# A change to a kernel

A Trainium2 kernel in raw Bass. Each change is traced through the code before it is run; then its result is given, and at the end why.

## The inputs

From the reference program:

~~~python
kernel_name = 'mk_gps_d2_gnn_r16_c71a63'
~~~

The reference program's inputs, by name, type and shape:

~~~text
x: float32 [625, 512]
src: int32 [20000]
dst: int32 [20000]
edge_weight: float32 [20000]
L0_gnn_weight: float32 [512, 512]
L0_mix_Wq: float32 [512, 512]
L0_mix_bq: float32 [512]
L0_mix_Wk: float32 [512, 512]
L0_mix_bk: float32 [512]
L0_mix_Wv: float32 [512, 512]
L0_mix_bv: float32 [512]
L0_mix_Wp: float32 [512, 512]
L0_mix_bp: float32 [512]
L0_ffn_ln1_g: float32 [512]
L0_ffn_ln1_b: float32 [512]
L0_ffn_Wq: float32 [512, 512]
L0_ffn_bq: float32 [512]
L0_ffn_Wk: float32 [512, 512]
L0_ffn_bk: float32 [512]
L0_ffn_Wv: float32 [512, 512]
L0_ffn_bv: float32 [512]
L0_ffn_Wo: float32 [512, 512]
L0_ffn_bo: float32 [512]
L0_ffn_gate_W: float32 [512, 8]
L0_ffn_gate_b: float32 [8]
L0_ffn_W1: float32 [8, 512, 2048]
L0_ffn_b1: float32 [8, 2048]
L0_ffn_W2: float32 [8, 2048, 512]
L0_ffn_b2: float32 [8, 512]
L1_gnn_Wq: float32 [2, 512, 512]
L1_gnn_bq: float32 [2, 512]
L1_gnn_Wk: float32 [2, 512, 512]
L1_gnn_Wv: float32 [2, 512, 512]
L1_gnn_Wo: float32 [2, 512, 512]
L1_gnn_bo: float32 [2, 512]
L1_gnn_W1: float32 [2, 128, 512]
L1_gnn_b1: float32 [2, 128]
L1_gnn_W2: float32 [2, 512, 128]
L1_gnn_b2: float32 [2, 512]
L1_gnn_g1: float32 [2, 512]
L1_gnn_beta1: float32 [2, 512]
L1_gnn_g2: float32 [2, 512]
L1_gnn_beta2: float32 [2, 512]
L1_gnn_ln_g: float32 [512]
L1_gnn_ln_b: float32 [512]
L1_mix_qkv_weight: float32 [1536, 512]
L1_mix_proj_weight: float32 [512, 512]
L1_mix_proj_bias: float32 [512]
L1_ffn_Wg: float32 [512, 8]
L1_ffn_W1: float32 [8, 512, 128]
L1_ffn_b1: float32 [8, 128]
L1_ffn_W2: float32 [8, 128, 512]
L1_ffn_b2: float32 [8, 512]
~~~

## The kernel

This version passes the check below. Parts that the changes do not touch are left out, as marked.

~~~python
from contextlib import ExitStack
import concourse.bass as bass
from concourse import mybir
F32 = mybir.dt.float32
BF16 = mybir.dt.bfloat16
FP16 = mybir.dt.float16
I32 = mybir.dt.int32
U32 = mybir.dt.uint32
F32R = mybir.dt.float32r
ALU = mybir.AluOpType
ACT = mybir.ActivationFunctionType
AX = mybir.AxisListType.X
N = 625
D = 512
P = 128
KC = D // P
NC = 5
NP = N // NC
# ... lines 19 to 22 left out
EX = 8
FF = 2048
FC = FF // P
# ... lines 26 to 29 left out
HD = 64
PAIRS = D // (2 * HD)
ASCALE = HD ** -0.5
HALF = [(0, 312), (312, 313)]
EVEN = [(0, 312), (312, 314)]
WIDE = [(0, 512), (512, 113)]
WMIN = 64
NO_EDGE = 1.0e30
EPS = 1e-5
COLS = {}
# ... lines 40 to 44 left out
    COLS[_name] = (_n, _w)
    _n += _w
NCOL = _n
ROWS = {n: i for i, n in enumerate(
# ... lines 49 to 63 left out
FIRST = {}
COUNT = {s: k for s, k, _ in STAGES}
# ... lines 66 to 70 left out
def build(nc, ins, out):
    ctx = ExitStack()
    with ctx:
        def sem(name):
            return ctx.enter_context(nc.semaphore(name))
        def sb(name, shape, dt=F32):
            return ctx.enter_context(nc.sbuf_tensor(name, shape, dt))
        xres = sb("xres", [NP, NC, D])
        cnt_adj = sb("cnt_adj", [NP, NC, N])
        ident = sb("ident", [P, P])
        cols = sb("cols", [P, NCOL])
        rows = sb("rows", [NP, len(ROWS), D])
        gate_b = sb("gate_b", [NP, EX])
        onesf = sb("onesf", [P, P])
# ... lines 85 to 91 left out
        small = sb("small", [P, 688])
        idx = sb("idx", [NP, NC], U32)
        bounds = sb("bounds", [1, 2, EX], I32)
        tiles = sb("tiles", [1, 3, EX], I32)
        AR = 8192 + 30901
        with nc.sbuf_tensor("one_dst", [NP, GT, 3, P], F32R) as one_dst_r, \
                nc.sbuf_tensor("one_src", [NP, GT, N + 1], F32R) as one_src_r:
            pass
        arena = sb("arena", [P, AR])
        def at(off, p, *dims):
            n = 1
            for d in dims:
                n *= d
            v = arena[0:p, off:off + n]
            if len(dims) == 2:
                return v.rearrange("p (a b) -> p a b", b=dims[1])
            if len(dims) == 3:
                return v.rearrange("p (a b c) -> p a b c", b=dims[1], c=dims[2])
            return v
        o_ring = 8192
        o_T = o_ring + 2 * KC * D
        o_N = o_T + 3 * KC * N
        o_A = o_N + 3 * NC * D
        o_M = o_A + 8500
# ... lines 116 to 124 stand in the diff
            n = 1
            for d in dims:
                n *= d
            w = n if dt in (F32, I32) else (n + 1) // 2
            v = arena[0:p, oa[0]:oa[0] + w]
            oa[0] += w
            assert oa[0] <= o_M
            if dt != F32:
                v = v.bitcast(dt)[:, 0:n]
            if len(dims) == 2:
                return v.rearrange("p (a b) -> p a b", b=dims[1])
            if len(dims) == 3:
                return v.rearrange("p (a b c) -> p a b c", b=dims[1], c=dims[2])
            return v
        srci, dsti = take(NP, ET, dt=I32), take(NP, ET, dt=I32)
        wgt = take(NP, ET)
        srcf, dstf, dstr = take(NP, ET), take(NP, ET), take(NP, NC, ET)
        wpart = take(NP, 2, ET)
        ind, ind2 = take(NP, NC, ET), take(NP, NC, ET)
        iota_src, iota_dst = take(NP, N + 1, dt=FP16), take(NP, NP + 1, dt=BF16)
        zero_bf = take(NP, P, dt=BF16)
        zero_rows_sb = take(TT, D)
# ... lines 147 to 160 stand in the diff
        mz = take(NP, 2, 8)
        Q2 = at(o_N + NC * D, P, KC, N)
        N4 = at(o_M, NP, NC, D)
        hid = at(o_A, P, N)
        GN = at(o_A + 3000, NP, NC, D)
        EW1 = [at(0, P, KC, FF), at(o_ring + 8192, P, KC, FF)]
        EW2 = [at(o_ring, P, FC, D), at(o_ring + 16384, P, FC, D)]
        o_E = o_ring + 3 * 8192
        xs = at(o_E, TT, D)
        xsT = at(o_E + 1024, P, KC, TT)
        hT = at(o_E + 1280, P, FC, TT)
        hs = at(o_E + 2304, P, FF // 2)
        ys = at(o_E + 3328, P, D // 2)
        eb2 = [at(o_E + 3584 + i * D // 2, P, D // 2) for i in range(2)]
        assert o_E + 3584 + D <= AR
        yg = at(o_N, NP, NC, D)
# ... lines 177 to 183 left out
        psum = ctx.enter_context(nc.psum_tensor("psum", [P, 8 * 512], F32))
        def bank(b, p, w, off=0):
            return psum[0:p, 512 * b + off:512 * b + off + w]
        xs_dram = nc.dram_tensor("token_rows", [(MAXT + 2) * TT, D], F32, kind="Internal").ap()
        ys_dram = nc.dram_tensor("expert_rows", [MAXT * TT, D], F32, kind="Internal").ap()
        unit_full, freed_a, freed_v = sem("unit_full"), sem("freed_a"), sem("freed_v")
        ld_edges, ld_x, ld_const = sem("ld_edges"), sem("ld_x"), sem("ld_const")
        ld_ring = [sem(f"ld_ring{i}") for i in range(2)]
        ld_ff = sem("ld_ff")
        consts = sem("consts")
        dve, actc = sem("dve"), sem("actc")
        ln_var, ln_sd, ln_out = sem("ln_var"), sem("ln_sd"), sem("ln_out")
        bn_var, bn_sd, bn_out = sem("bn_var"), sem("bn_sd"), sem("bn_out")
        range_full, range_ready, chunk_ind = sem("range_full"), sem("range_ready"), sem("chunk_ind")
        hot_ready = [sem(f"hot_ready{c}") for c in range(NC)]
        hot_free = [sem(f"hot_free{c}") for c in range(NC)]
        hot_plain = [sem(f"hot_plain{c}") for c in range(NC)]
        hot_scaled = [sem(f"hot_scaled{c}") for c in range(NC)]
        adj_full, adj_out = sem("adj_full"), sem("adj_out")
# ... lines 203 to 214 stand in the diff
        M = {n: sem(f"moe_{n}") for n in (
            "first0", "first1", "second0", "second1", "xs", "xsT", "xsTv", "h", "hs", "hT", "ha", "y", "yv",
            "st", "done")}
        p_top, pb_l = sem("p_top"), sem("pb_l")
        gl_in, gl_out = sem("gl_in"), sem("gl_out")
        h_in, h_g = sem("h_in"), sem("h_g")
        l1w, b2w = sem("l1w"), sem("b2w")
        x_done, stored = sem("x_done"), sem("stored")
        def full(eng, stage, i):
            eng.wait_ge(unit_full, FIRST[stage] + i % COUNT[stage] + 1)
        def stage_out(eng, stage, upto=None):
            last = FIRST[stage] + (COUNT[stage] if upto is None else upto) - 1
            for e, s in (("a", freed_a), ("v", freed_v)):
                if e in UNIT[FIRST[stage]:last + 1]:
                    eng.wait_ge(s, freed_count(e, last))
# ... lines 230 to 233 left out
        nbq = small[:, 600:600 + 3 * KC]
        block = ctx.enter_context(nc.Block())
        col = lambda name, i=0: cols[:, COLS[name][0] + i:COLS[name][0] + i + 1]
        row = lambda name: rows[:, ROWS[name], :]
        @block.sync
        def _(sp):
            sp.dma_start(srci, ins["src"]).then_inc(ld_edges, 16)
            sp.dma_start(dsti, ins["dst"]).then_inc(ld_edges, 16)
            sp.dma_start(wgt, ins["edge_w"]).then_inc(ld_edges, 16)
            sp.dma_start(xres[:], ins["x"]).then_inc(ld_x, 16)
            sp.dma_start(ring[0], ins["gnnW"]).then_inc(ld_ring[0], 16)
            sp.dma_start(ring[1], ins["mixWq"]).then_inc(ld_ring[1], 16)
            sp.dma_start(cols[:], ins["cols"]).then_inc(ld_const, 16)
            sp.dma_start(rows[:], ins["rows"].partition_broadcast(NP)).then_inc(ld_const, 16)
            sp.dma_start(gate_b[:], ins["gate_b"].partition_broadcast(NP)).then_inc(ld_const, 16)
            sp.dma_start(b2rows[:], ins["l1_b2"]).then_inc(ld_const, 16)
            sp.dma_start(gateW[:, 0:KC * EX], ins["gateW"]).then_inc(ld_const, 16)
            sp.dma_start(gateW1[:, 0:KC * EX], ins["gateW1"]).then_inc(ld_const, 16)
            def ring_load(n):
                full(sp, RING[n - 2][1], -1)
                sp.dma_start(ring[n % 2], ins[RING[n][0]]).then_inc(ld_ring[n % 2], 16)
# ... lines 255 to 273 stand in the diff
            def first_weights(buf, expert):
                sp.dma_start(EW1[buf], ins["moeW1"][expert]).then_inc(M[f"first{buf}"], 16)
            def second_weights(buf, expert):
                sp.dma_start(EW2[buf], ins["moeW2"][expert]).then_inc(M[f"second{buf}"], 16)
                for q in range(2):
                    sp.dma_start(eb2[buf][q * TT:(q + 1) * TT, :],
                                 ins["moe_b2"][expert, q * (D // 2):(q + 1) * (D // 2)].partition_broadcast(TT)
                                 ).then_inc(M[f"second{buf}"], 16)
            full(sp, "ao", -1)
            second_weights(0, 0)
            full(sp, "gate0", -1)
# ... lines 285 to 288 left out
            with sp.Fori(0, EX // 2 - 1) as i:
# ... lines 290 to 297 left out
            def ff_loads(l):
                sp.dma_start(ffW1[:], ins[f"ffW1_{l}"]).then_inc(ld_ff, 16)
                sp.dma_start(ffW2[:], ins[f"ffW2_{l}"]).then_inc(ld_ff, 16)
            def later_loads():
# ... lines 302 to 304 left out
                sp.dma_start(l1W1, ins["l1W1"]).then_inc(l1w, 16)
                sp.dma_start(l1W2, ins["l1W2"]).then_inc(l1w, 16)
# ... lines 307 to 321 left out
        def _(pool):
# ... lines 323 to 330 left out
            pool.memset(onesf[:], 1.0).then_inc(consts, 1)
            pool.memset(zero_bf, 0.0).then_inc(consts, 1)
            pool.memset(twos[:], 2.0).then_inc(consts, 1)
            pool.memset(ident[:], 0.0).then_inc(consts, 1)
# ... lines 335 to 350 left out
            for c in range(NC):
                full(pool, "tT", c)
                pool.tensor_tensor(N3[:, c, :], N3[:, c, :], row("ln1_g"), ALU.mult).then_inc(token_rows, 1)
            for c in range(NC):
                pool.wait_ge(token_rows, c + 1)
                pool.tensor_tensor(N3[:, c, :], N3[:, c, :], row("ln1_b"), ALU.add).then_inc(token_rows, 1)
# ... lines 357 to 369 left out
            with pool.Fori(0, total_tiles) as g:
                pool.wait_ge(M["xsT"], g + 2)
                pool.dma_start(xs, xs_dram[bass.ds((g + 2) * TT, TT), :]).then_inc(M["xs"], 16)
# ... lines 373 to 379 left out
            pool.nop().then_inc(M["done"], 1)
            for c in range(NC):
                pool.indirect_dma_start(
                    out=yg[:, c, :], out_offset=None, in_=ys_dram,
                    in_offset=bass.IndirectOffsetOnAxis(ap=idx[:, c:c + 1], axis=0)).then_inc(gathered[c], 16)
            pool.wait_ge(ln_out, 4 * NC)
            for n, name in enumerate(["ln_b", "proj_b"]):
                for c in range(NC):
                    if n:
                        pool.wait_ge(x_biased, c + 1)
                    pool.tensor_tensor(xres[:, c, :], xres[:, c, :], row(name), ALU.add).then_inc(x_biased, 1)
# ... lines 391 to 393 left out
        def _(pe):
# ... lines 395 to 497 left out
            stage_out(pe, "mk")
            stage_out(pe, "mv")
            key_values("mkv", N1, N3)
            stage_out(pe, "mq")
            stage_out(pe, "mkv")
            query_products("mo", T2, 130)
            rows_to_cols("moT", N2, lambda c: stage_out(pe, "mo", 2 * c + 2))
            stage_out(pe, "moT")
            product_rows("mp", T3, 4)
            rows_to_cols("yT", N1, lambda c: pe.wait_ge(ln_out, NC + c + 1))
# ... lines 508 to 596 stand in the diff
            stage_out(pe, "tT")
            def gates(stage, srcT, W):
                b = take_bank(stage, 0)
                for c in range(NC):
                    for k in range(KC):
                        mm = pe.matmul(bank(b, NP, WMIN, WMIN * c), srcT[:, k, c * NP:(c + 1) * NP],
# ... lines 603 to 610 left out
            for d in range(1, NC + 1):
                mm = pe.matmul(bank(b, NP, EX * (NC + 1 - d), EX * d), onesf[0:NP, 0:NP],
# ... lines 613 to 615 left out
            pe.nop().then_inc(M["y"], 1)
# ... lines 617 to 728 left out
        def _(act):
            def chunk_view(b):
                return bank(b, P, KC * NP).rearrange("p (k n) -> p k n", k=KC)
            def cols_out(stage, dst):
                for c in range(NC):
                    full(act, stage, c)
                    act.activation(dst[:, :, c * NP:(c + 1) * NP], chunk_view(unit_bank(stage, c)),
                                   ACT.Copy).then_inc(freed_a, 1)
            def rows_out(stage, dst, func=ACT.Copy):
                for c in range(NC):
                    full(act, stage, c)
                    act.activation(dst[:, c, :], bank(unit_bank(stage, c), NP, D), func).then_inc(freed_a, 1)
# ... lines 741 to 745 left out
            for c in range(NC):
                first = act.value_load(bounds[0:1, 0, c:c + 1], min_val=0, max_val=EG - 1)
                k = act.value_load(bounds[0:1, 1, c:c + 1], min_val=1, max_val=EG)
                with act.Fori(0, k) as j:
                    g = nc.s_assert_within(first + j, 0, EG - 1,
                                           skip_runtime_bounds_check_because="a chunk's groups end below EG")
                    for s in range(GT):
                        act.wait_ge(hot_plain[c], j * GT + s + 1)
                        e = bass.ds(g * GT + s, 1)
                        for v in range(2):
                            done = act.activation(one_dst_r[:, s, v, 0:NP], one_dst_r[:, s, 2, 0:NP], ACT.Copy,
                                                  scale=wpart[:, v, e])
# ... lines 758 to 760 left out
                for q in range(4):
                    o, w = HALF[q % 2]
                    dst = (Wrows if q < 2 else cnt_adj)[:, c, o:o + w]
                    act.activation(dst, bank(b0 + q, NP, w), ACT.Copy).then_inc(adj_out, 1)
            cols_out("xnT0", T1)
            rows_out("hp", N2)
# ... lines 767 to 772 stand in the diff
                act.activation(fm[0:p, 1, 0:w], fm[0:p, 0, 0:w], ACT.Exp).then_inc(fm_exp, 1)
            cols_out("moT", T3)
            deviation(1)
# ... lines 776 to 839 stand in the diff
            deviation(2)
            for c in range(NC):
                full(act, "tT", c)
                for k in range(KC):
                    i_ = act.activation(T3[:, k, c * NP:(c + 1) * NP], bank(unit_bank("tT", c), P, NP, NP * k),
                                        ACT.Identity, bias=col("ln1_b", k), scale=col("ln1_g", k))
                i_.then_inc(freed_a, 1)
            act.wait_ge(gl_in, 1)
            act.activation(small[0:NP, 240:280], small[0:NP, 160:200], ACT.Exp).then_inc(gl_out, 1)
            act.wait_ge(slots_ready, 1)
            act.activation(small[0:1, 94:95], onesf[0:1, 0:1], ACT.Gelu_apprx_tanh)
            with act.Fori(0, EX) as e:
                k = act.value_load(tiles[0:1, 0, bass.ds(e, 1)], min_val=1, max_val=KT)
                b0 = act.value_load(tiles[0:1, 1, bass.ds(e, 1)], min_val=0, max_val=MAXT - 1)
                with act.Fori(0, k) as j:
                    g = b0 + j
                    act.wait_ge(M["y"], g + 1)
                    for b in range(2):
                        act.wait_ge(M["hT"], g * 2 + b + 1)
                        for j4 in range(4):
                            for q in range(2):
                                f = q * (FC // 2) + b * 4 + j4
                                done = act.activation(hT[:, f, :], bank(2 + b, P, TT, P * j4 + TT * q),
                                                      ACT.Gelu_apprx_tanh,
                                                      bias=cols[:, bass.ds(e * FC + (COLS["moe_b1"][0] + f), 1)])
# ... lines 865 to 870 left out
            for l in range(2):
# ... lines 872 to 877 left out
                for h, (o, w) in enumerate(HALF):
                    full(act, f"ffa{l}", h)
                    act.activation(hid[:, o:o + w], bank(unit_bank(f"ffa{l}", h), P, w), ACT.Relu,
                                   bias=col(f"b1{l}")).then_inc(freed_a, 1)
# ... lines 882 to 894 left out
            act.activation(small[0:NP, 240:280], small[0:NP, 160:200], ACT.Exp).then_inc(gl_out, 1)
            for w in range(2):
                for h, (o, n) in enumerate([(0, 4 * NP), (4 * NP, NP)]):
                    full(act, "pb", 2 * w + h)
                    act.activation(PB[:, w, o:o + n], bank(unit_bank("pb", 2 * w + h), P, n), ACT.Copy).then_inc(freed_a, 1)
            for n in range(16):
                f, h = divmod(n, 2)
                w = HALF[h][1]
                for q in range(2):
                    act.wait_ge(h_in, 2 * n + q + 1)
                    act.activation(hb[:, 2 + q, 0:w], hb[:, q, 0:w], ACT.Gelu, bias=col("l1_b1", f)).then_inc(h_g, 1)
        @block.vector
        def _(ve):
            done = [0]
            def link(ins_):
                done[0] += 1
                ins_.then_inc(dve, 1)
                ve.wait_ge(dve, done[0])
            def chunk_stats(src, c):
                return ve.bn_stats(small[0:NP, 6 * c:6 * c + 6], src[:, c, :])
            def layer_norm(n, src, dst, stats=True):
# ... lines 916 to 923 left out
                ve.tensor_scalar(small[0:NP, 30:35], mv[:, :, 1], EPS, None, ALU.add).then_inc(ln_var, 1)
# ... lines 925 to 936 left out
            ve.scalar_tensor_tensor(ind2, dstr, float(NP), ind, ALU.is_lt, ALU.mult).then_inc(chunk_ind, 1)
# ... lines 938 to 960 left out
            for c in range(NC):
                first = ve.value_load(bounds[0:1, 0, c:c + 1], min_val=0, max_val=EG - 1)
                k = ve.value_load(bounds[0:1, 1, c:c + 1], min_val=1, max_val=EG)
                with ve.Fori(0, k) as j:
                    g = nc.s_assert_within(first + j, 0, EG - 1,
                                           skip_runtime_bounds_check_because="a chunk's groups end below EG")
                    for s in range(GT):
                        ve.wait_ge(hot_free[c], j * GT + s + 1)
                        e = bass.ds(g * GT + s, 1)
                        ve.tensor_scalar(one_dst_r[:, s, 2, 0:NP], iota_dst[:, 0:NP], dstr[:, c, e], None,
                                         ALU.is_equal).then_inc(hot_plain[c], 1)
                        ve.tensor_scalar(one_src_r[:, s, :], iota_src[:, :], srcf[:, e], None,
                                         ALU.is_equal).then_inc(hot_ready[c], 1)
# ... lines 974 to 979 stand in the diff
                                             ALU.max, ALU.add)
                i_.then_inc(freed_v, 1)
            ve.wait_ge(ld_const, 16 * 6)
            for n in range(8):
                m, h = divmod(n, 2)
                o, w = HALF[h]
                full(ve, "mq", n)
                b = unit_bank("mq", n)
                ve.tensor_scalar(fm[:, 0, 0:w], bank(b, P, w), col("mix_bq", m), 0.0, ALU.add, ALU.min).then_inc(fm_min, 1)
                link(ve.tensor_scalar(fm[:, 2, 0:w], bank(b, P, w), col("mix_bq", m), 1.0, ALU.add, ALU.add))
# ... lines 990 to 993 left out
            for c in range(NC):
                full(ve, "mk", c)
# ... lines 996 to 1001 left out
            for c in range(NC):
                full(ve, "mv", c)
                ve.tensor_tensor(N3[:, c, :], bank(unit_bank("mv", c), NP, D), row("mix_bv"), ALU.add).then_inc(freed_v, 1)
# ... lines 1005 to 1036 left out
            def add_rows(stage, base, dst, bias):
                for c in range(NC):
                    full(ve, stage, c)
                    i_ = ve.tensor_tensor(dst[:, c, :], bank(unit_bank(stage, c), NP, D), base[:, c, :], ALU.add)
                    if bias:
                        link(i_)
                        i_ = ve.tensor_tensor(dst[:, c, :], dst[:, c, :], row(bias), ALU.add)
                    i_.then_inc(freed_v, 1)
                    ve.wait_ge(freed_v, freed_count("v", FIRST[stage] + c))
                    i_ = chunk_stats(dst, c)
                link(i_)
            diagonal_blocks("mkv", 64, 1)
            divided("mo", 64, N2)
            add_rows("mp", xres, xres, "mix_bp")
            layer_norm(1, xres, N1, stats=False)
            for a, name in enumerate(["ffn_bq", "bq0", "bq1"]):
                ve.tensor_scalar(nbq[:, a * KC:(a + 1) * KC], cols[:, COLS[name][0]:COLS[name][0] + KC], -ASCALE,
# ... lines 1054 to 1110 stand in the diff
            lg = small[0:NP, 160:200].rearrange("p (c e) -> p c e", e=EX)
            ex = small[0:NP, 240:280].rearrange("p (c e) -> p c e", e=EX)
            one = small[0:NP, 640:680].rearrange("p (c e) -> p c e", e=EX)
            tmp = small[0:NP, 280:320].rearrange("p (c e) -> p c e", e=EX)
            mx = small[0:NP, 320:325]
            sm = small[0:NP, 325:330]
            gw = small[0:NP, 330:335]
            v5 = small[0:NP, 335:340]
            bc = lambda x: x.unsqueeze(2).to_broadcast([NP, NC, EX])
            def exp_gates(stage, n, bias):
                full(ve, stage, 0)
                v = bank(unit_bank(stage, 0), NP, NC * WMIN).rearrange("p (c e) -> p c e", e=WMIN)[:, :, 0:EX]
                if bias:
                    i_ = ve.tensor_tensor(lg, v, gate_b[:].unsqueeze(1).to_broadcast([NP, NC, EX]), ALU.add)
# ... lines 1125 to 1129 left out
                ve.tensor_tensor(lg, lg, bc(mx), ALU.subtract).then_inc(gl_in, 1)
# ... lines 1131 to 1143 left out
            ve.tensor_tensor(one, e8.unsqueeze(1).to_broadcast([NP, NC, EX]), bc(v5), ALU.is_equal).then_inc(gates_ready, 1)
# ... lines 1145 to 1166 left out
            ve.tensor_tensor(tmp, bank(b, NP, NC * EX).rearrange("p (c e) -> p c e", e=EX),
                             big.unsqueeze(1).to_broadcast([NP, NC, EX]), ALU.add).then_inc(freed_v, 1)
# ... lines 1169 to 1177 left out
            ve.nop().then_inc(M["yv"], 1)
# ... lines 1179 to 1182 left out
            with ve.Fori(0, EX // 2) as i:
                for par in range(2):
                    k = ve.value_load(tiles[0:1, 0, bass.ds(i * 2 + par, 1)], min_val=1, max_val=KT)
                    b0 = ve.value_load(tiles[0:1, 1, bass.ds(i * 2 + par, 1)], min_val=0, max_val=MAXT - 1)
                    with ve.Fori(0, k) as j:
# ... lines 1188 to 1193 left out
                        ve.wait_ge(M["st"], g * 32 + 16)
                        ve.wait_ge(M[f"second{par}"], i * 48 + 48)
                        ve.tensor_tensor(ys, bank(4, P, D // 2), eb2[par], ALU.add).then_inc(M["yv"], 1)
            for c in range(NC):
                ve.wait_ge(gathered[c], 16)
                link(ve.scalar_tensor_tensor(xres[:, c, :], yg[:, c, :], gw[:, c:c + 1], xres[:, c, :], ALU.mult, ALU.add))
# ... lines 1200 to 1207 stand in the diff
                        i_ = ve.bn_stats(small[:, 400 + 12 * m + 6 * h:406 + 12 * m + 6 * h], T2[:, m, o:o + w])
                link(i_)
                for m in range(KC):
                    i_ = ve.bn_aggr(small[:, 460 + 2 * m:462 + 2 * m], small[:, 400 + 12 * m:412 + 12 * m])
                link(i_)
                mv = small[:, 460:468].rearrange("p (m t) -> p m t", t=2)
                ve.tensor_scalar(small[:, 30:34], mv[:, :, 1], EPS, None, ALU.add).then_inc(bn_var, 1)
                ve.wait_ge(bn_sd, n + 1)
                link(ve.reciprocal(small[:, 470:474], small[:, 40:44]))
                link(ve.tensor_tensor(small[:, 474:478], small[:, 470:474], cols[:, COLS[g][0]:COLS[g][0] + 4], ALU.mult))
                link(ve.tensor_tensor(small[:, 478:482], small[:, 474:478], mv[:, :, 0], ALU.mult))
                link(ve.tensor_tensor(small[:, 482:486], cols[:, COLS[beta][0]:COLS[beta][0] + 4], small[:, 478:482],
                                      ALU.subtract))
                for m in range(KC):
                    i_ = ve.tensor_scalar(T2[:, m, :], T2[:, m, :], small[:, 474 + m:475 + m], small[:, 482 + m:483 + m],
                                          ALU.mult, ALU.add)
                    i_.then_inc(bn_out, 1)
                ve.wait_ge(bn_out, 4 * (n + 1))
            def add_cols(stage, base, bias):
                for n in range(8):
# ... lines 1228 to 1230 left out
                    ve.scalar_tensor_tensor(T2[:, m, o:o + w], bank(unit_bank(stage, n), P, w), col(bias, m),
                                            base[:, m, o:o + w], ALU.add, ALU.add).then_inc(freed_v, 1)
# ... lines 1233 to 1264 left out
            for w in range(2):
                ve.tensor_copy(pbl[:, w, :, :], pr[:, :, w].unsqueeze(2).to_broadcast([NP, NC, P])).then_inc(pb_l, 1)
            stage_out(ve, "pb")
            for n in range(16):
# ... lines 1269 to 1273 left out
                for q in range(2):
                    ve.tensor_tensor(hb[:, q, 0:w], bank(b, P, w), PB[:, q, o:o + w], ALU.mult).then_inc(h_in, 1)
                ve.wait_ge(h_g, 2 * n + 2)
                ve.tensor_tensor(h1T[:, f, o:o + w], hb[:, 2, 0:w], hb[:, 3, 0:w], ALU.add).then_inc(freed_v, 1)
                ve.wait_ge(freed_v, freed_count("v", FIRST[stage] + u))
            for c in range(NC):
                full(ve, "o1", c)
                ve.tensor_tensor(xres[:, c, :], bank(unit_bank("o1", c), NP, D), xres[:, c, :], ALU.add).then_inc(x_done, 1)
def kernel(**inputs):
# ... lines 1283 to 1326 left out
    ins = {k[3:]: nc.dram_tensor(k, v.shape, mybir.dt.from_np(v.dtype), kind="ExternalInput").ap()
# ... lines 1328 to 1332 left out
~~~

## The check

Each version is built for the chip and then run in the instruction-level simulator with its race detector on. The run must end, and the outputs must be finite and agree with the reference within bounds. A version can fail by a data race, a semaphore race, a deadlock, NaN or inf, wrong values, a read of memory that it has not written, or a refusal by the build. The simulator fills memory that was never written with NaN and refuses most reads of bytes that still belong to an earlier tile.

## Change 1, to the kernel above

~~~diff
--- before.py
+++ after.py
@@ -116,9 +116,8 @@
         ring = [at(o_ring + i * KC * D, P, KC, D) for i in range(2)]
         T1, T2, T3 = [at(o_T + i * KC * N, P, KC, N) for i in range(3)]
         N1, N2, N3 = [at(o_N + i * NC * D, NP, NC, D) for i in range(3)]
-        maskb = at(o_M, NP, NC, N)
+        Wrows = at(o_M, NP, NC, N)
         assert o_M + NC * N <= AR
-        Wrows = maskb
         WT = at(o_T + KC * N, NP, NC, N)
         oa = [o_A]
         def take(p, *dims, dt=F32):
@@ -147,14 +146,19 @@
         iota_g = take(1, 2, EG)
         g_cnt, g_a, g_b = [take(1, NC, EG) for i in range(3)]
         g_lo, g_hi, g_n = [take(1, NC) for i in range(3)]
+        aw = at(AR - 3 * KC * P, P, 3, KC * P).rearrange("p w (k n) -> p w k n", n=P)
         oa[0] = o_A
-        aw = take(P, 3, KC, P)
-        qt, kt = take(P, N), take(P, N)
-        vv = take(NP, NC, P)
-        Pr = take(NP, 2, N)
-        diag = take(NP, 4, NP)
-        inv_rows = take(P, NP)
-        PT = take(NP, 2 * NC, 2 * NP)
+        qt = [at(o_A + i * N, P, N) for i in range(2)]
+        kt = [at(o_A + (2 + i) * N, P, N) for i in range(2)]
+        o_v = o_A + 4 * N
+        vv = [at(o_v + i * NC * P, NP, NC, P) for i in range(2)]
+        o_s = o_v + 2 * NC * P
+        Sx = [[at(o_s + (2 * u + h) * N, NP, N) for h in range(2)] for u in range(3)]
+        o_p = o_s + 6 * N
+        PT = at(o_p, NP, 2 * NC, 2 * NP)
+        assert o_p + 4 * NC * NP <= AR - 3 * KC * P
+        lnc = [at(o_M + i * N, NP, N) for i in range(2)]
+        zero_col = ident[0:NP, P - 1:P]
         oa[0] = o_A
         fm = take(P, 4, D)
         bd = take(P, KC, 132)
@@ -203,12 +207,12 @@
         fm_min, fm_exp = sem("fm_min"), sem("fm_exp")
         bd_zero = sem("bd_zero")
         token_rows, x_biased = sem("token_rows"), sem("x_biased")
-        mask_ready, nbq_ready = sem("mask_ready"), sem("nbq_ready")
+        mask_max, mask_ln, nbq_ready = sem("mask_max"), sem("mask_ln"), sem("nbq_ready")
         A = []
         for a in range(3):
             A.append({n: sem(f"att{a}_{n}") for n in (
-                "wqk", "wv", "q", "k", "v", "qc", "kc", "vc", "score", "max", "exp", "sum", "prob", "pT", "pTc",
-                "bc", "bcc", "av", "ctx")})
+                "wq", "wk", "wv", "proj", "qk", "vc", "score", "max", "exp", "sum", "prob", "pT", "pTc",
+                "av", "ctx")})
         gates_ready, slots_ready, scattered, zero_rows = (
             sem("gates_ready"), sem("slots_ready"), sem("scattered"), sem("zero_rows"))
         gathered = [sem(f"gathered{c}") for c in range(NC)]
@@ -255,19 +259,22 @@
             def attention_loads(a, name, between=lambda: None):
                 s = A[a]
                 def load(i):
-                    sp.dma_start(aw[:, 0:2], ins[name][i][:, 0:2]).then_inc(s["wqk"], 16)
+                    if i:
+                        sp.wait_ge(s["proj"], 6 * (i - 1) + 4)
+                    sp.dma_start(aw[:, 0:1], ins[name][i][:, 0:1]).then_inc(s["wq"], 16)
+                    sp.dma_start(aw[:, 1:2], ins[name][i][:, 1:2]).then_inc(s["wk"], 16)
+                    if i:
+                        sp.wait_ge(s["proj"], 6 * (i - 1) + 6)
                     sp.dma_start(aw[:, 2:3], ins[name][i][:, 2:3]).then_inc(s["wv"], 16)
                 load(0)
                 between()
-                with sp.Fori(0, PAIRS - 1) as i:
-                    sp.wait_ge(s["k"], i + 1)
-                    sp.wait_ge(s["v"], i + 1)
-                    load(i + 1)
+                for i in range(1, PAIRS):
+                    load(i)
             sp.wait_ge(adj_full, NC)
             sp.dma_start(EW1[0], ins["moeW1"][0]).then_inc(M["first0"], 16)
             for n in range(2, 6):
                 ring_load(n)
-            stage_out(sp, "yT")
+            full(sp, "WT", -1)
             sp.wait_ge(zero_rows, 16 * (2 * MAXT + 1))
             sp.wait_ge(M["st"], 16)
             attention_loads(0, "att0")
@@ -508,89 +515,90 @@
             stage_out(pe, "yT")
             def attention(a, srcT):
                 s = A[a]
-                pe.nop().then_inc(s["ctx"], 1)
-                def projection(w, i):
-                    for h, (o, n) in enumerate(WIDE):
+                def projection(i, n):
+                    b = 6 + n % 2
+                    if n < 2:
+                        if i:
+                            pe.wait_ge(s["vc"], 2 * (i - 1) + n + 1)
+                    else:
+                        pe.wait_ge(s["qk"], 4 * i + n - 1)
+                    if n == 0:
+                        pe.wait_ge(s["wq"], 16 * (i + 1))
+                    elif n == 1:
+                        pe.wait_ge(s["wk"], 16 * (i + 1))
+                    elif n == 4:
+                        pe.wait_ge(s["wv"], 16 * (i + 1))
+                    if n < 4:
+                        w = 0 if n in (0, 3) else 1
+                        o, width = HALF[n // 2]
                         for k in range(KC):
-                            mm = pe.matmul(bank(2 * w + h, P, n), aw[:, w, k, :], srcT[:, k, o:o + n],
+                            mm = pe.matmul(bank(b, P, width), aw[:, w, k, :], srcT[:, k, o:o + width],
                                            start=(k == 0), stop=(k == KC - 1))
-                    mm.then_inc(s["qk"[w]], 1)
-                def scores(i, t):
-                    c, hh = divmod(t, 2)
-                    if t < 2:
-                        pe.wait_ge(s["qc"], i + 1)
-                        pe.wait_ge(s["kc"], i + 1)
                     else:
-                        pe.wait_ge(s["exp"], i * 10 + t - 1)
-                    for h, (o, n) in enumerate(WIDE):
-                        mm = pe.matmul(bank(2 * (t % 2) + h, NP, n), qt[hh * HD:(hh + 1) * HD, c * NP:(c + 1) * NP],
-                                       kt[hh * HD:(hh + 1) * HD, o:o + n], start=True, stop=True)
+                        for j, c in enumerate(range(3) if n == 4 else range(3, 5)):
+                            for k in range(KC):
+                                mm = pe.matmul(bank(b, NP, P, P * j), srcT[:, k, c * NP:(c + 1) * NP], aw[:, 2, k, :],
+                                               start=(k == 0), stop=(k == KC - 1))
+                    mm.then_inc(s["proj"], 1)
+                def scores(u):
+                    i, c = divmod(u, NC)
+                    q, k = qt[i % 2], kt[i % 2]
+                    if c == 0:
+                        pe.wait_ge(s["qk"], 4 * i + 3)
+                    elif c == 2:
+                        pe.wait_ge(s["qk"], 4 * i + 4)
+                    if u:
+                        pe.wait_ge(s["max"], 2 * u)
+                    for h, at_, o, n in ((0, 512, 512, N - 512), (1, 1024, N - 512, 512),
+                                         (0, 0, 0, 512), (1, 1536 - N, 0, N - 512)):
+                        mm = pe.matmul(psum[0:NP, at_:at_ + n], q[h * HD:(h + 1) * HD, c * NP:(c + 1) * NP],
+                                       k[h * HD:(h + 1) * HD, o:o + n], start=True, stop=True)
                     mm.then_inc(s["score"], 1)
-                def values(i):
-                    pe.wait_ge(s["wv"], i * 16 + 16)
-                    for c in range(NC):
-                        for k in range(KC):
-                            mm = pe.matmul(bank(4, NP, P, P * c), srcT[:, k, c * NP:(c + 1) * NP], aw[:, 2, k, :],
-                                           start=(k == 0), stop=(k == KC - 1))
-                    mm.then_inc(s["v"], 1)
-                def turned(i, t):
-                    c, hh = divmod(t, 2)
-                    if a:
-                        pe.wait_ge(s["sum"], i * 20 + 2 * t + 1)
-                    else:
-                        pe.wait_ge(s["exp"], i * 10 + t + 1)
-                    if t == 0:
-                        pe.wait_ge(s["vc"], i + 1)
-                    elif hh == 0:
-                        pe.wait_ge(s["pTc"], i * 15 + 3 * c)
-                    if hh or t == 0:
-                        pe.wait_ge(s["bcc"], i * 5 + c + 1)
+                def turned(u):
+                    for h in range(2):
+                        pe.wait_ge(s["prob"], 2 * u + h + 1)
+                        if u:
+                            pe.wait_ge(s["pTc"], 3 * (u - 1) + h + 1)
+                        for j in range(4):
+                            mm = pe.transpose(bank(3 + h, NP, NP, NP * j), Sx[u % 3][h][:, j * NP:(j + 1) * NP],
+                                              ident[0:NP, 0:NP])
+                        mm.then_inc(s["pT"], 1)
+                    if u:
+                        pe.wait_ge(s["pTc"], 3 * u)
+                        pe.wait_ge(s["ctx"], u)
+                    for h in range(2):
+                        mm = pe.transpose(bank(5, NP, NP, NP * h), Sx[u % 3][h][:, 4 * NP:N], ident[0:NP, 0:NP])
+                    mm.then_inc(s["pT"], 1)
+                def context(u):
+                    i, c = divmod(u, NC)
+                    pe.wait_ge(s["pTc"], 3 * u + 3)
+                    if c == 0:
+                        pe.wait_ge(s["vc"], 2 * i + 2)
                     for j in range(NC):
-                        b, o = (4 + hh, NP * j) if j < 4 else (6, NP * hh)
-                        mm = pe.transpose(bank(b, NP, NP, o), Pr[:, t % 2, j * NP:(j + 1) * NP], ident[0:NP, 0:NP])
-                    mm.then_inc(s["pT"], 1)
-                def context(i, c):
-                    pe.wait_ge(s["pTc"], i * 15 + 3 * c + 3)
-                    pe.wait_ge(s["prob"], i * 10 + 2 * c + 2)
-                    for hh in range(2):
-                        mm = pe.matmul(psum[hh * HD:(hh + 1) * HD, 6 * 512 + 256:6 * 512 + 256 + NP],
-                                       onesf[0:NP, 0:HD], diag[:, (2 * c + hh) % 4, :], start=True, stop=True)
-                    mm.then_inc(s["bc"], 1)
-                    pe.wait_ge(s["ctx"], i * 5 + c + 1)
-                    for j in range(NC):
-                        for hh in range(2):
-                            mm = pe.matmul(psum[hh * HD:(hh + 1) * HD, 7 * 512:7 * 512 + NP],
-                                           vv[:, j, hh * HD:(hh + 1) * HD],
-                                           PT[:, c % 2 * NC + j, hh * NP:(hh + 1) * NP],
+                        for h in range(2):
+                            mm = pe.matmul(psum[h * HD:(h + 1) * HD, 5 * 512 + 256:5 * 512 + 256 + NP],
+                                           vv[i % 2][:, j, h * HD:(h + 1) * HD],
+                                           PT[:, u % 2 * NC + j, h * NP:(h + 1) * NP],
                                            start=(j == 0), stop=(j == NC - 1))
                     mm.then_inc(s["av"], 1)
-                def pair(i, last):
-                    for t in range(10):
-                        scores(i, t)
-                        if t == 1:
-                            values(i)
-                        if t >= 2:
-                            turned(i, t - 2)
-                        if t >= 4 and t % 2 == 0:
-                            context(i, t // 2 - 2)
-                    if not last:
-                        pe.wait_ge(s["wqk"], i * 16 + 32)
-                        pe.wait_ge(s["exp"], i * 10 + 9)
-                        projection(0, i + 1)
-                    turned(i, 8)
-                    context(i, 3)
-                    turned(i, 9)
-                    if not last:
-                        pe.wait_ge(s["exp"], i * 10 + 10)
-                        projection(1, i + 1)
-                    context(i, 4)
-                pe.wait_ge(s["wqk"], 16)
-                projection(0, 0)
-                projection(1, 0)
-                with pe.Fori(0, PAIRS - 1) as i:
-                    pair(i, False)
-                pair(PAIRS - 1, True)
-                pe.wait_ge(s["ctx"], 5 * PAIRS + 1)
+                for n in range(4):
+                    projection(0, n)
+                scores(0)
+                projection(0, 4)
+                scores(1)
+                projection(0, 5)
+                for u in range(PAIRS * NC):
+                    i, c = divmod(u, NC)
+                    if u + 2 < PAIRS * NC:
+                        scores(u + 2)
+                    if i + 1 < PAIRS:
+                        for n in ((0, 1), (2,), (3,), (4,), (5,))[c]:
+                            projection(i + 1, n)
+                    if u:
+                        context(u - 1)
+                    turned(u)
+                context(PAIRS * NC - 1)
+                pe.wait_ge(s["ctx"], PAIRS * NC)
             attention(0, T1)
             product_rows("ao", T2, 5)
             rows_to_cols("tT", N3, lambda c: pe.wait_ge(ln_out, 2 * NC + c + 1))
@@ -767,6 +775,9 @@
             for s in range(NC):
                 full(act, "WT", 2 * s)
                 act.activation(WT[:, s, 0:4 * NP], bank(unit_bank("WT", 2 * s), NP, 4 * NP), ACT.Copy).then_inc(freed_a, 1)
+            for c in range(NC):
+                act.wait_ge(mask_max, c + 1)
+                act.activation(lnc[c % 2], lnc[c % 2], ACT.Ln).then_inc(mask_ln, 1)
             for n in range(8 + NC):
                 act.wait_ge(fm_min, n + 1)
                 p, w = (P, HALF[n % 2][1]) if n < 8 else (NP, D)
@@ -776,64 +787,48 @@
             cols_out("yT", T1)
             def attention(a, bk):
                 s = A[a]
-                def queries(i):
-                    act.wait_ge(s["q"], i + 1)
-                    act.activation(qt, psum[:, 0:N], ACT.Identity, bias=nbq[:, bass.ds(i + a * KC, 1)],
-                                   scale=-ASCALE).then_inc(s["qc"], 1)
-                def keys(i):
-                    act.wait_ge(s["k"], i + 1)
-                    if bk:
-                        act.activation(kt, psum[:, 1024:1024 + N], ACT.Identity,
-                                       bias=cols[:, bass.ds(i + COLS[bk][0], 1)]).then_inc(s["kc"], 1)
+                def projected(i, n):
+                    act.wait_ge(s["proj"], 6 * i + n + 1)
+                    o, w = HALF[n // 2]
+                    src = bank(6 + n % 2, P, w)
+                    if n in (0, 3):
+                        act.activation(qt[i % 2][:, o:o + w], src, ACT.Identity, bias=nbq[:, i + a * KC:i + a * KC + 1],
+                                       scale=-ASCALE).then_inc(s["qk"], 1)
+                    elif bk:
+                        act.activation(kt[i % 2][:, o:o + w], src, ACT.Identity, bias=col(bk, i)).then_inc(s["qk"], 1)
                     else:
-                        act.activation(kt, psum[:, 1024:1024 + N], ACT.Copy).then_inc(s["kc"], 1)
-                def exponentials(i, t):
-                    act.wait_ge(s["max"], i * 10 + t + 1)
-                    if t >= 2:
-                        act.wait_ge(s["pT"], i * 10 + t - 1)
-                    sc = psum[0:NP, 1024 * (t % 2):1024 * (t % 2) + N]
-                    nmax = small[0:NP, 80 + t:81 + t]
-                    act.activation(Pr[:, t % 2, :], sc, ACT.Exp, bias=nmax, scale=-1.0,
-                                   accum_out=None if a else small[0:NP, 120 + t:121 + t]).then_inc(s["exp"], 1)
-                def turned_out(i, t):
-                    c, hh = divmod(t, 2)
-                    act.wait_ge(s["pT"], i * 10 + t + 1)
-                    if hh == 0:
-                        if c >= 2:
-                            act.wait_ge(s["av"], i * 5 + c - 1)
-                        else:
-                            act.wait_ge(s["ctx"], i * 5 + 1)
-                    act.activation(PT[:, c % 2 * NC:c % 2 * NC + 4, hh * NP:(hh + 1) * NP],
-                                   bank(4 + hh, NP, 4 * NP).rearrange("p (j n) -> p j n", j=4),
-                                   ACT.Copy).then_inc(s["pTc"], 1)
-                    if hh:
-                        act.activation(PT[:, c % 2 * NC + 4, :], bank(6, NP, 2 * NP), ACT.Copy).then_inc(s["pTc"], 1)
-                def inverses_out(i, c):
-                    act.wait_ge(s["bc"], i * 5 + c + 1)
-                    act.wait_ge(s["ctx"], i * 5 + c + 1)
-                    act.activation(inv_rows, bank(6, P, NP, 256), ACT.Copy).then_inc(s["bcc"], 1)
-                def pair(i, last):
-                    for t in range(10):
-                        if t >= 2:
-                            turned_out(i, t - 2)
-                        exponentials(i, t)
-                        if t >= 4 and t % 2 == 0:
-                            inverses_out(i, t // 2 - 2)
-                    if not last:
-                        queries(i + 1)
-                    turned_out(i, 8)
-                    inverses_out(i, 3)
-                    turned_out(i, 9)
-                    if not last:
-                        keys(i + 1)
-                    inverses_out(i, 4)
-                act.nop().then_inc(s["bcc"], 1)
+                        act.activation(kt[i % 2][:, o:o + w], src, ACT.Copy).then_inc(s["qk"], 1)
+                def exponentials(u):
+                    for h in range(2):
+                        act.wait_ge(s["max"], 2 * u + h + 1)
+                        n = 2 * (u % 3) + h
+                        act.activation(Sx[u % 3][h], Sx[u % 3][h], ACT.Exp, bias=small[0:NP, 80 + n:81 + n], scale=-1.0,
+                                       accum_out=small[0:NP, 120 + n:121 + n]).then_inc(s["exp"], 1)
+                def turned_out(u):
+                    if u >= 2:
+                        act.wait_ge(s["av"], u - 1)
+                    for h in range(2):
+                        act.wait_ge(s["pT"], 3 * u + h + 1)
+                        act.activation(PT[:, u % 2 * NC:u % 2 * NC + 4, h * NP:(h + 1) * NP],
+                                       bank(3 + h, NP, 4 * NP).rearrange("p (j n) -> p j n", j=4),
+                                       ACT.Copy).then_inc(s["pTc"], 1)
+                    act.wait_ge(s["pT"], 3 * u + 3)
+                    act.activation(PT[:, u % 2 * NC + 4, :], bank(5, NP, 2 * NP), ACT.Copy).then_inc(s["pTc"], 1)
                 act.activation(small[0:1, 95 + a:96 + a], onesf[0:1, 0:1], ACT.Exp)
-                queries(0)
-                keys(0)
-                with act.Fori(0, PAIRS - 1) as i:
-                    pair(i, False)
-                pair(PAIRS - 1, True)
+                for n in range(4):
+                    projected(0, n)
+                exponentials(0)
+                exponentials(1)
+                for u in range(PAIRS * NC):
+                    i, c = divmod(u, NC)
+                    if u:
+                        turned_out(u - 1)
+                    if u + 2 < PAIRS * NC:
+                        exponentials(u + 2)
+                    if i + 1 < PAIRS:
+                        for n in ((0, 1), (2,), (3,), (), ())[c]:
+                            projected(i + 1, n)
+                turned_out(PAIRS * NC - 1)
             act.wait_ge(ld_const, 16 * 6)
             act.wait_ge(nbq_ready, 3)
             attention(0, "ffn_bk")
@@ -974,6 +969,15 @@
             for s in range(NC):
                 full(ve, "WT", 2 * s + 1)
                 ve.tensor_copy(WT[:, s, 4 * NP:N], bank(unit_bank("WT", 2 * s + 1), NP, NP)).then_inc(freed_v, 1)
+            def mask_count(c):
+                ve.tensor_scalar(lnc[c % 2], cnt_adj[:, c, :], 1.0, None, ALU.max).then_inc(mask_max, 1)
+            mask_count(0)
+            for c in range(NC):
+                if c + 1 < NC:
+                    mask_count(c + 1)
+                link(ve.tensor_scalar(cnt_adj[:, c, :], cnt_adj[:, c, :], 0.5, NO_EDGE, ALU.is_lt, ALU.mult))
+                ve.wait_ge(mask_ln, c + 1)
+                link(ve.tensor_tensor(cnt_adj[:, c, :], cnt_adj[:, c, :], lnc[c % 2], ALU.subtract))
             for c in range(NC):
                 full(ve, "agg", c)
                 i_ = ve.scalar_tensor_tensor(xres[:, c, :], bank(unit_bank("agg", c), NP, D), 0.0, xres[:, c, :],
@@ -1054,57 +1058,56 @@
                                  None, ALU.mult).then_inc(nbq_ready, 1)
             def attention(a, bv, dst):
                 s = A[a]
-                def values(i):
-                    ve.wait_ge(s["v"], i + 1)
-                    for c, w in ((0, 4), (4, 1)):
-                        src_ = bank(4 + c // 4, NP, P * w).rearrange("p (c d) -> p c d", d=P)
-                        if bv:
-                            b_ = rows[:, ROWS[bv], bass.ds(i * P, P)].unsqueeze(1).to_broadcast([NP, w, P])
-                            i_ = ve.tensor_tensor(vv[:, c:c + w, :], src_, b_, ALU.add)
-                        else:
-                            i_ = ve.tensor_copy(vv[:, c:c + w, :], src_)
-                    i_.then_inc(s["vc"], 1)
-                def largest(i, t):
-                    ve.wait_ge(s["score"], i * 10 + t + 1)
-                    sc = psum[0:NP, 1024 * (t % 2):1024 * (t % 2) + N]
-                    if a:
-                        ve.memset(small[0:1, 90 + t:91 + t], 0.0)
-                        ve.tensor_tensor_reduce(sc, sc, maskb[:, t // 2, :], 1.0, 3.0e38, ALU.add, ALU.min,
-                                                small[0:NP, 80 + t:81 + t]).then_inc(s["max"], 1)
+                def values(i, n):
+                    ve.wait_ge(s["proj"], 6 * i + n + 1)
+                    c, w = (0, 3) if n == 4 else (3, 2)
+                    src_ = bank(6 + n % 2, NP, P * w).rearrange("p (c d) -> p c d", d=P)
+                    if bv:
+                        b_ = rows[:, ROWS[bv], i * P:(i + 1) * P].unsqueeze(1).to_broadcast([NP, w, P])
+                        ve.tensor_tensor(vv[i % 2][:, c:c + w, :], src_, b_, ALU.add).then_inc(s["vc"], 1)
                     else:
-                        ve.tensor_reduce(small[0:NP, 80 + t:81 + t], sc, AX, ALU.min).then_inc(s["max"], 1)
-                def sums(i, t):
-                    total = small[0:NP, 120 + t:121 + t]
-                    inv = small[0:NP, 140 + t:141 + t]
-                    n = 2 if a else 1
-                    ve.wait_ge(s["exp"], i * 10 + t + 1)
-                    if a:
-                        ve.tensor_tensor_reduce(Pr[:, t % 2, :], Pr[:, t % 2, :], cnt_adj[:, t // 2, :], 1.0, 1e-16,
-                                                ALU.mult, ALU.add, total).then_inc(s["sum"], 1)
-                        ve.wait_ge(s["sum"], i * 20 + 2 * t + 1)
+                        ve.tensor_copy(vv[i % 2][:, c:c + w, :], src_).then_inc(s["vc"], 1)
+                def largest(u):
+                    ve.wait_ge(s["score"], u + 1)
+                    if u >= 3:
+                        ve.wait_ge(s["pT"], 3 * (u - 2))
+                    for h, o in ((0, 0), (1, 1536 - N)):
+                        n = 2 * (u % 3) + h
+                        mask = cnt_adj[:, u % NC, :] if a else zero_col.to_broadcast([NP, N])
+                        ve.tensor_tensor_reduce(Sx[u % 3][h], psum[0:NP, o:o + N], mask, 1.0, NO_EDGE / 10, ALU.add,
+                                                ALU.min, small[0:NP, 80 + n:81 + n]).then_inc(s["max"], 1)
+                def scaled(u):
+                    n = 2 * (u % 3)
+                    total, inv = small[0:NP, 120 + n:122 + n], small[0:NP, 140 + n:142 + n]
+                    ve.wait_ge(s["exp"], 2 * u + 2)
+                    ve.tensor_scalar(total, total, 1.0e-16, None, ALU.add).then_inc(s["sum"], 1)
+                    ve.wait_ge(s["sum"], 2 * u + 1)
                     ve.reciprocal(inv, total).then_inc(s["sum"], 1)
-                    ve.wait_ge(s["sum"], i * (10 * n) + n * (t + 1))
-                    if t >= 4:
-                        ve.wait_ge(s["av"], i * 5 + t // 2 - 1)
-                    ve.tensor_scalar(diag[:, t % 4, :], ident[0:NP, 0:NP], inv, None,
-                                     ALU.mult).then_inc(s["prob"], 1)
-                def context_out(i, c):
-                    ve.wait_ge(s["av"], i * 5 + c + 1)
-                    ve.wait_ge(s["bcc"], i * 5 + c + 2)
-                    ve.tensor_tensor(dst[:, bass.ds(i, 1), c * NP:(c + 1) * NP], bank(7, P, NP).unsqueeze(1),
-                                     inv_rows.unsqueeze(1), ALU.mult).then_inc(s["ctx"], 1)
-                with ve.Fori(0, PAIRS) as i:
-                    for t in range(11):
-                        if t < 10:
-                            largest(i, t)
-                        if t >= 1:
-                            sums(i, t - 1)
-                        if t == 1:
-                            values(i)
-                        if t >= 5 and t % 2:
-                            context_out(i, t // 2 - 2)
-                    context_out(i, 3)
-                    context_out(i, 4)
+                    ve.wait_ge(s["sum"], 2 * u + 2)
+                    for h in range(2):
+                        ve.tensor_scalar(Sx[u % 3][h], Sx[u % 3][h], inv[:, h:h + 1], None,
+                                         ALU.mult).then_inc(s["prob"], 1)
+                def context_out(u):
+                    i, c = divmod(u, NC)
+                    ve.wait_ge(s["av"], u + 1)
+                    ve.tensor_copy(dst[:, i, c * NP:(c + 1) * NP],
+                                   psum[:, 5 * 512 + 256:5 * 512 + 256 + NP]).then_inc(s["ctx"], 1)
+                largest(0)
+                values(0, 4)
+                largest(1)
+                values(0, 5)
+                scaled(0)
+                for u in range(PAIRS * NC):
+                    i, c = divmod(u, NC)
+                    if u + 1 < PAIRS * NC:
+                        scaled(u + 1)
+                    if u + 2 < PAIRS * NC:
+                        largest(u + 2)
+                    if i + 1 < PAIRS and c >= 3:
+                        values(i + 1, c + 1)
+                    if u:
+                        context_out(u - 1)
+                context_out(PAIRS * NC - 1)
             attention(0, "ffn_bv", T2)
             add_rows("ao", N1, N2, "ffn_bo")
             layer_norm(2, N2, N3, stats=False)
@@ -1200,8 +1203,6 @@
                 i_ = chunk_stats(xres, c)
             link(i_)
             layer_norm(3, xres, N2, stats=False)
-            ve.tensor_scalar(maskb, cnt_adj[:], 0.5, NO_EDGE, ALU.is_lt, ALU.mult).then_inc(mask_ready, 1)
-            ve.wait_ge(mask_ready, 1)
             def batch_norm(n, g, beta):
                 for m in range(KC):
                     for h, (o, w) in enumerate(HALF):
~~~

### Trace

1. The hunks, in order.
 - Layout 1: `maskb` goes; `Wrows` keeps o_M.
 - Layout 2: `aw` moves to the arena's end; `qt`, `kt`, `vv` doubled; `Sx` three deep by two heads; `PT`; `lnc` at o_M; `zero_col` is a column of `ident`.
 - Semaphores: `mask_ready` becomes `mask_max`, `mask_ln`; the attention set is renamed.
 - sync: loads of `aw` split in three, and the gate `stage_out(sp, "yT")` becomes `full(sp, "WT", -1)`.
 - PE: projections on banks 6/7, scores on banks 0-2, transposes on 3-5, context in bank 5.
 - ACT: Ln loop; attention rewritten.
 - DVE: mask built early into `cnt_adj`; attention rewritten; late `maskb` removed.

2. Space. o_ring = 8192; o_T = 8192+4096 = 12288; o_N = 12288+7500 = 19788; o_A = 19788+7680 = 27468; o_M = 35968; AR = 39093; o_M+3125 = 39093, exactly AR. `aw` starts at 39093-1536 = 37557. o_v = 27468+2500 = 29968; o_s = 29968+1280 = 31248; o_p = 31248+3750 = 34998; `PT` holds 10*250 = 2500, so it ends at 37498 <= 37557. The assert's 4*NC*NP = 2500 agrees. The arena does not grow.

3. Overlaps with old contents. `aw` covers 37557-39093, within `Wrows` (35968-39093) and N4 (o_M, 2560 wide, to 38528). `PT` covers 34998-37498, also in `Wrows`, N4 and `lnc` (35968-37218). Does `lnc` overwrite `Wrows` while it is read? `Wrows` feeds the WT transposes on PE. The Vector loop reaches `mask_count(0)` after `full(ve, "WT", 2 * s + 1)` for s = 4, index 9, the last WT unit, so every WT transpose has completed. That closes `lnc` against `Wrows`. N4's other users lie in left-out lines.

4. `aw` load. `full(sp, "WT", -1)`: (-1) % COUNT is the last unit, so the WT transposes have finished and `Wrows` is dead. sync then waits `zero_rows` and `M["st"]`. `aw` misses `lnc` (37218 < 37557) and `fm`, `bd` near o_A. Does N4 matter? Its use is unseen here.

5. The early mask. The old code kept counts in `cnt_adj` and multiplied exponentials by them. The new mask is -(ln max(cnt,1)) plus 1e30 where cnt < 0.5. Scores are negated (scale -ASCALE), so exp(-(x - ln cnt)) = cnt*exp(-x), as before. `cnt_adj` was filled by ACT `adj_out`. Does DVE wait for those writes? The ACT queue issues `adj_out` copies before the WT copies, and units of WT need `Wrows` from the same ACT writes, so PE's WT transposes wait on `adj_out` presumably. For q order, `Wrows` q 0,1 precede `cnt_adj` q 2,3; a PE wait for the last chunk could count 4*c+2 only. The printed lines omit PE's wait and the layer between. The "WT" wait counting 4*(c+1) is not visible. ACT's FIFO copies complete in order per the stream, yet a race detector may need the semaphore. The deciding line is left out.

6. Who else reads `cnt_adj` as counts? In the old code only `sums` of a>0 and `maskb`; both gone. The a=0 path uses `zero_col`.

7. `zero_col = ident[0:NP, P-1:P]`: NP = 125, column 127; the identity's ones in that column sit on row 127 only, so rows 0-124 are zero. `.to_broadcast([NP, N])` gives a step-0 SBUF operand. PSUM scores as first input, SBUF second: one PSUM input, legal.

8. Mask loop hazards. c=0: `mask_count(0)` to lnc[0]; `mask_count(1)` to lnc[1]; then tensor_scalar on `cnt_adj[0]` in place. Does it race with `mask_count(0)` reading `cnt_adj[:,0,:]` earlier on the same engine? Likely not. ACT wrote lnc[0] at Ln 0, and DVE waited mask_ln 1. ACT's Ln c waits mask_max c+1. mask_max 2 may be met only by the second increment, in order. Ordered. ACT and DVE do not deadlock: WT copies on ACT precede Ln, with no later dependency.

9. Does ACT's Ln stall others? The agg units on DVE come after; ACT's next is `fm_min`, produced after agg. Fine. Ln and Exp table loads are placed automatically.

10. PE projection run. i=0: n=0 bank 6 with wq; n=1 bank 7 with wk; n=2 waits qk>=1; n=3 waits qk>=2. ACT: n=0 qt, n=1 kt, n=2 kt second half, n=3 qt second half; qk reaches 4. PE uses w = 0 for n in (0,3), 1 for (1,2): same pairing, and HALF[n//2] agrees. scores(0) waits qk>=3: qt[0:312], kt whole. Chunks c=0,1 need qt columns 0-249; c=2 covers 250-374, needing qk 4. scores(1) c=1 fine. projection(0,4) waits qk>=3 (bank 6 freed by n=2); n=5 waits qk>=4. Next pair n=0 waits vc>=1 of pair 0 (2*0+0+1), bank 6; n=1 vc>=2. Closed.

11. Score layout. Head 0 at columns 0-624; head 1 at 1536-625 = 911 to 1535. Matmuls: at 512 width 113; at 1024 with o=113 width 512; at 0; at 911 width 113 to 1023. Each within a bank. `start=True` in bank 1 for h=0 (512-624) and h=1 (911-1023): the second clears bits, not data, and nothing accumulates. Heads use row groups 0-63 and 64-127, both writing bank 1. Different row tiles into one bank at the same time is the hazard the Trainium skill's page on PSUM names. Order is h0 bank1, h1 bank2, h0 bank0, h1 bank1: adjacent matmuls target distinct banks, with two between the bank-1 pair. The h1 bank-1 matmul follows h0 bank-0, width 512, on the same row group as the earlier one, and matmuls complete in order; so the first has finished. The deliberate order closes it.

12. Context: heads on column groups 0-63/64-127 with full K rows, bank 5 cols 256-380; transposes at bank 5 cols 0-249. Context start bits per quadrant: j=0 `start` on each half, distinct quadrants. The transposes in bank 5 clear bits, but `turned` follows a finished context on PE order. DVE reads bank 5 in `context_out` while PE transposes into it? `turned(u)` waits ctx >= u before bank 5, ctx u meaning context_out(u-1). ACT reads bank 5 at pTc 3u+3, and context(u) waits it. Next `turned` waits pTc 3u. Closed. DVE's `context_out` against ACT's bank-5 read: the latter needs pT 3u+3, after ctx. Ordered.

13. Banks 0-2 scores: waits max >= 2u. Banks 3,4: pTc per head, value 3(u-1)+h+1. Banks 6/7 shared between two stages with full waits.

14. `Sx` reuse: largest(u) waits pT 3(u-2) = turned(u-3) done. `small` 80-85, 120-125: `total` of u reused by exponentials(u+3), after max. inv is rewritten after the exp wait. Scaled's tensor_scalar reads inv after sum 2u+2. In `largest` the same-engine writes follow PE-ordered waits. `prob` waits per head; PE gets prob 2u+h+1. Bias of exp waits max. Good. `accum_out` at a>0 includes counts via mask; closed.

15. `PT` half u%2 reuse: ACT waits av >= u-1, context(u-2) done. qt[i%2] for i+2: projected(i+2,0) at u with c=0 of pair i+1; PE projection for i+2 came after scores(u+2), so pair i scores are done in PE order, and proj increments. vv[i%2] rewritten by values(i+2) at pair i+1 c=3: pair i contexts done before PE proj. Closed.

16. Deadlock check at u=0: PE scores(2) waits qk 4, max 4; DVE does largest(0), values(0,4), largest(1) (score 2: PE issued), values(0,5), scaled(0) waits exp 2, then scaled(1), largest(2). PE projection(1,0) waits wq 32: sync waits proj 4. n=1 waits vc 2. turned(0) prob 2. u=3: projection(1,4) waits qk 4+3=7, given by ACT at its u=1; wv at proj>=6. DVE values(1,4) at u=3. u=4 n=5 qk 8 at ACT u=2. ACT u=1 turned_out(0) needs pT from PE turned(0): issued. PE u=1 context(0) needs pTc 3. DVE u=1 context_out(0). scores(u+2) at u=3, u+2=5 needs qk 7, PE projections n=0..3 of pair 1 issued at u=0..2, ACT projected at u=0..2. scores at u=3 needs max 10 for u=5: largest(4) at DVE u=2, waiting pT 6, PE turned(1). Fine. ACT u=2 exponentials(4) likewise. No cycle.

17. End of one attention: bank reuse by "ao" via PE's ctx wait 20. Later aw load for a=1 needs a left-out `later_loads`. `yg`, `EW1[1]` (from 16384+... 16384 to 24576) and expert buffers lie before o_E+4096 = 36864+4096 = 40960? o_E = 8192+24576 = 32768, `eb2` ends 32768+3584+512 = 36864. `eb2`/`second_weights` load after `full(sp,"ao",-1)`: `EW2[0]` at 8192 only; `eb2[0]` at 36352-36608, inside `PT` (34998-37498). The "ao" units come after all contexts, so `PT` is dead. `xs_dram` zero rows source near o_A: `zero_rows_sb` is waited by `zero_rows` on sync; `qt` etc. are written after wq, which follows that wait. Closed.

18. Forecast. The riskiest new access is the bank-1 score pair across row groups, closed by the issue order in step 11; the unseen wait on `cnt_adj` in step 5 and N4 remain. The forecast is a pass.

Verdict before the run: it passes the check (chance of passing: 71 in 100).

### Result

The version failed with a data race.

~~~text
PsumBankConflict: PSUM bank conflict (core 0): PE WRITE(psum) and the earlier PE WRITE(psum) both use PSUM bank 1, partitions 0-31, and nothing orders them: the earlier instruction is PE instruction #1397 and engine PE is only synchronized with PE instructions through #1392. PSUM collision: two Tensor Engine matmuls from different row tiles (stationary operands at SBUF partitions 0 and 64, tiling mode 64x128) write the same PSUM bank quadrant (partitions 0-124 and 0-124) without ordering. The PE array runs different row tiles of one tiling mode concurrently; on trn2 this is NRT error 1004 (PSUM_COLLISION) at 4 or more fp32 columns per matmul and silently wrong sums at 1-2 columns.
Prior Instruction I-1181 :  PE Matmult wait:S[att0_qk]>=3 out=[dt.float32@psum_set+512:[[4096, 125], [1, 113]]] in=[dt.float32@arena_set+29230:[[39093, 64], [1, 113]], dt.float32@arena_set+27468:[[39093, 64], [1, 125]]] start_tensor_calc=True stop_tensor_calc=True tile_size=(64, 128) tile_position=(0, 0) 
Current Instruction I-1184 :  PE Matmult out=[dt.float32@psum_set+911:[[4096, 125], [1, 113]]] in=[dt.float32@arena_set+2530670:[[39093, 64], [1, 113]], dt.float32@arena_set+2529420:[[39093, 64], [1, 125]]] start_tensor_calc=True stop_tensor_calc=True tile_size=(64, 128) tile_position=(64, 0)  update:S[att0_score]++1
~~~

## Trying a fix

The message sets two writes by `scores(0)` against each other: I-1181, head 0, columns 512-624, and I-1184, head 1, columns 911-1023. Both fall in bank 1, partitions 0-124, with stationary operands at partitions 0 and 64. The new layout, `at_` values 512 and 1536 - N, makes the heads share that bank. Between them stand only the writes at 1024 and 0, and no wait. Step 11 takes completion in issue order for enough, but row tiles of one tiling mode run concurrently, so the second can write before the first ends. `pe.wait_ge(s["max"], 2 * u)` orders only successive calls. A completion count on the first write, awaited before the fourth, would repair it. Separate banks would need four, and 3 to 7 are taken. `scores` serves all three attentions.

~~~diff
--- before.py
+++ after.py
@@ -212,5 +212,5 @@
         for a in range(3):
             A.append({n: sem(f"att{a}_{n}") for n in (
-                "wq", "wk", "wv", "proj", "qk", "vc", "score", "max", "exp", "sum", "prob", "pT", "pTc",
+                "wq", "wk", "wv", "proj", "qk", "vc", "edge", "score", "max", "exp", "sum", "prob", "pT", "pTc",
                 "av", "ctx")})
         gates_ready, slots_ready, scattered, zero_rows = (
@@ -552,6 +552,10 @@
                     for h, at_, o, n in ((0, 512, 512, N - 512), (1, 1024, N - 512, 512),
                                          (0, 0, 0, 512), (1, 1536 - N, 0, N - 512)):
+                        if at_ == 1536 - N:
+                            pe.wait_ge(s["edge"], u + 1)
                         mm = pe.matmul(psum[0:NP, at_:at_ + n], q[h * HD:(h + 1) * HD, c * NP:(c + 1) * NP],
                                        k[h * HD:(h + 1) * HD, o:o + n], start=True, stop=True)
+                        if at_ == 512:
+                            mm.then_inc(s["edge"], 1)
                     mm.then_inc(s["score"], 1)
                 def turned(u):
~~~

Each call raises `edge` once, on head 0's bank-1 matmul, and waits for u + 1 before head 1's. The wait depends only on an earlier PE instruction, so it adds no cycle, and the next increment follows it. Across calls `max` already orders bank 1. Three semaphores are added where the change had removed twelve from the attention set. The remaining risk is what the early stop hid: later `aw` loads and `PT` against `N4`, whose uses are left out. A pass is likely. Chance of passing: 77 in 100.

The patched version passed the check.

The run bears out the cause. The count on head 0's bank-1 matmul supplies the missing completion order in all three attentions, and the layout stays. It gives up only the freedom of head 1's last matmul to start before head 0's bank-1 piece has finished. No other printed place needs the same mend. The pass also shows no second fault behind the first in this check; the patched version was not run on a chip.

## Why change 1 failed

Different row tiles may not write one bank at the same time, and software must order them: so the Trainium skill's PSUM page and the message. An increment on a matmul fires at its completion. In the passing kernel `2 * (t % 2) + h`, with `hh` equal to `t % 2`, gave each head its own two banks.

Whether these two writes would overlap on trn2 is unclear: a 512-column matmul on each row tile lies between them.

The trace in hindsight. Step 11 found the exact pair and closed it wrongly: "matmuls complete in order; so the first has finished". The Trainium skill's TensorE page says that starts and ends are monotone. That makes the earlier end no later than the later one; it does not put the earlier end before the later start. The same page shows matmuls on distinct row groups running together, and the drain of one overlapping the next.

"The deliberate order closes it" took the tuple order as a guard. In the printed loop no `wait_ge` stands between the four matmuls, and the only increment, `score`, follows the last. Step 18 then named this access the riskiest and leaned on step 11.

Step 17 also writes o_E as 36864 before using 32768; the buffer bounds that it then draws use the right value.

To carry over. When a change packs the outputs of two row tiles of one tiling mode into one PSUM bank quadrant, look for a wait or an explicit drain between the two writes. In-order completion and other matmuls issued between them do not show that the first has finished before the second starts.
